# Staging and scheduling of the last expert's second-matrix chunks between the two MoE layers

A Trainium2 kernel in raw Bass, reviewed for correctness before it was run.

## The reference

~~~python
import numpy as np
import jax
import jax.numpy as jnp
def _softmax(x, axis=-1):
    return jax.nn.softmax(x, axis=axis)
def _gelu(x):
    return jax.nn.gelu(x, approximate=True)
def _silu(x):
    return jax.nn.silu(x)
def _sigmoid(x):
    return jax.nn.sigmoid(x)
def _layernorm(x, axis=-1, eps=1e-05):
    m = jnp.mean(x, axis=axis, keepdims=True)
    v = jnp.var(x, axis=axis, keepdims=True)
    return (x - m) / jnp.sqrt(v + eps)
def _scatter_add(tgt, idx, src, axis=0):
    return tgt.at[idx].add(src)
def _segment_sum(src, seg, n):
    return jax.ops.segment_sum(src, seg, n)
kernel_name = 'mk_xattn_ffn_d2_seqx_r4_0787e5'
def setup_inputs(seed: int=0):
    np.random.seed(seed)
    _w = jnp.asarray
    def _rec_inputs():
        import jax
        import jax.numpy as jnp
        _rk = jax.random.key(seed)
        x = -0.0002928 + 1 * jax.random.normal(jax.random.fold_in(_rk, 1), (2, 1024, 256), jnp.float32)
        _lenS = 1024 - jax.random.randint(jax.random.fold_in(_rk, 7), (2,), 0, max(1, 1024 // 4) + 1, jnp.int32)
        _lenS2 = 77 - jax.random.randint(jax.random.fold_in(_rk, 8), (2,), 0, max(1, 77 // 4) + 1, jnp.int32)
        _ctx_1024P = jax.random.normal(jax.random.fold_in(_rk, 11), (2, 16, 256), jnp.float32)
        _ctx_1024c = jax.random.dirichlet(jax.random.fold_in(_rk, 511), 0.3 * jnp.ones((16,), jnp.float32), (2, 77))
        _ctx_1024t = jnp.einsum('bsk,bkd->bsd', _ctx_1024c, _ctx_1024P)
        _ctx_1024t = _ctx_1024t * jax.lax.rsqrt(jnp.mean(jnp.square(_ctx_1024t)) + 1e-12) * 0.953939
        ctx_1024 = -1.39393e-06 + 0.999914 * (_ctx_1024t + 0.3 * jax.random.normal(jax.random.fold_in(_rk, 611), (2, 77, 256), jnp.float32))
        return (x, ctx_1024)
    x, ctx_1024 = _rec_inputs()
    def _L0_xattn_setup():
        import jax, jax.numpy as jnp
        import numpy as np
        EPS = 1e-06
        def rmsnorm(x, scale):
            ms = jnp.mean(jnp.square(x), axis=-1, keepdims=True)
            return x * jax.lax.rsqrt(ms + EPS) * scale
        key = jax.random.key(seed)
        ks = jax.random.split(key, 8)
        B, Q, K, D, H, DH = (2, 512, 512, 256, 16, 64)
        s = 1.0 / np.sqrt(D)
        return {'inputs_q': jax.random.normal(ks[0], (B, Q, D), jnp.float32), 'inputs_kv': jax.random.normal(ks[1], (B, K, D), jnp.float32), 'Wq': jax.random.normal(ks[2], (D, H, DH), jnp.float32) * s, 'Wk': jax.random.normal(ks[3], (D, H, DH), jnp.float32) * s, 'Wv': jax.random.normal(ks[4], (D, H, DH), jnp.float32) * s, 'scale_q': jnp.ones((DH,), jnp.float32), 'scale_k': jnp.ones((DH,), jnp.float32), 'Wo': jax.random.normal(ks[5], (H, DH, D), jnp.float32) * (1.0 / np.sqrt(H * DH)), 'bo': jnp.zeros((D,), jnp.float32)}
    _L0_xattn_all = _L0_xattn_setup()
    _L0_xattn_in = {k: v for k, v in _L0_xattn_all.items() if k in ('Wq', 'Wk', 'Wv', 'scale_q', 'scale_k', 'Wo', 'bo')}
    del _L0_xattn_all
    def _L0_ffn_setup():
        import jax, jax.numpy as jnp
        import numpy as np
        D, H, E, K = (256, 256, 8, 2)
        def _moe(x, router_w, w_in, b_in, w_out, b_out):
            B, S, Dm = x.shape
            T = B * S
            x2 = x.reshape(T, Dm)
            logits = x2 @ router_w
            probs = jax.nn.softmax(logits, axis=-1)
            top_p, top_e = jax.lax.top_k(probs, K)
            flat_e = top_e.reshape(-1)
            flat_p = top_p.reshape(-1)
            tok = jnp.repeat(jnp.arange(T), K)
            order = jnp.argsort(flat_e)
            se, sp, st = (flat_e[order], flat_p[order], tok[order])
            xd = x2[st]
            N = xd.shape[0]
            h = jnp.zeros((N, H), x.dtype)
            for e in range(E):
                m = (se == e)[:, None]
                h = h + jnp.where(m, jax.nn.gelu(xd @ w_in[e] + b_in[e]), 0.0)
            y = jnp.zeros((N, Dm), x.dtype)
            for e in range(E):
                m = (se == e)[:, None]
                y = y + jnp.where(m, h @ w_out[e] + b_out[e], 0.0)
            y = y * sp[:, None]
            out = jnp.zeros((T, Dm), x.dtype).at[st].add(y)
            return out.reshape(B, S, Dm)
        key = jax.random.key(seed)
        ks = jax.random.split(key, 5)
        s = lambda k, shape, scale: jax.random.normal(k, shape, dtype=jnp.float32) * scale
        return {'input_batch': s(ks[0], (2, 128, D), 1.0), 'router_w': s(ks[1], (D, E), D ** (-0.5)), 'w_in': s(ks[2], (E, D, H), D ** (-0.5)), 'b_in': jnp.zeros((E, H), jnp.float32), 'w_out': s(ks[3], (E, H, D), H ** (-0.5)), 'b_out': jnp.zeros((E, D), jnp.float32)}
    _L0_ffn_all = _L0_ffn_setup()
    _L0_ffn_in = {k: v for k, v in _L0_ffn_all.items() if k in ('router_w', 'w_in', 'b_in', 'w_out', 'b_out')}
    del _L0_ffn_all
    def _L1_xattn_setup():
        import jax, jax.numpy as jnp
        import numpy as np
        D1, D2, D3 = (256, 256, 256)
        key = jax.random.key(seed)
        k1, k2, kw, kb = jax.random.split(key, 4)
        x1 = jax.random.normal(k1, (8, 512, D1), dtype=jnp.float32)
        x2 = jax.random.normal(k2, (8, 512, D2), dtype=jnp.float32)
        bound = 1.0 / np.sqrt(D1 + D2)
        W = jax.random.uniform(kw, (D3, D1 + D2), minval=-bound, maxval=bound, dtype=jnp.float32)
        b = jax.random.uniform(kb, (D3,), minval=-bound, maxval=bound, dtype=jnp.float32)
        return {'x1': x1, 'x2': x2, 'W': W, 'b': b}
    _L1_xattn_all = _L1_xattn_setup()
    _L1_xattn_in = {k: v for k, v in _L1_xattn_all.items() if k in ('W', 'b')}
    del _L1_xattn_all
    def _L1_ffn_setup():
        import jax, jax.numpy as jnp
        import numpy as np
        B, S, D, H, E, K = (4, 512, 256, 1024, 8, 2)
        key = jax.random.key(seed)
        ks = jax.random.split(key, 7)
        s_d = 1.0 / np.sqrt(D)
        s_h = 1.0 / np.sqrt(H)
        return {'x': jax.random.normal(ks[0], (B, S, D), dtype=jnp.float32), 'router_w': jax.random.uniform(ks[1], (E, D), jnp.float32, -s_d, s_d), 'router_b': jax.random.uniform(ks[2], (E,), jnp.float32, -s_d, s_d), 'w1': jax.random.uniform(ks[3], (E, H, D), jnp.float32, -s_d, s_d), 'b1': jax.random.uniform(ks[4], (E, H), jnp.float32, -s_d, s_d), 'w2': jax.random.uniform(ks[5], (E, D, H), jnp.float32, -s_h, s_h), 'b2': jax.random.uniform(ks[6], (E, D), jnp.float32, -s_h, s_h)}
    _L1_ffn_all = _L1_ffn_setup()
    _L1_ffn_in = {k: v for k, v in _L1_ffn_all.items() if k in ('router_w', 'router_b', 'w1', 'b1', 'w2', 'b2')}
    del _L1_ffn_all
    return {'x': x, 'ctx_1024': ctx_1024, 'L0_xattn_Wq': _L0_xattn_in['Wq'], 'L0_xattn_Wk': _L0_xattn_in['Wk'], 'L0_xattn_Wv': _L0_xattn_in['Wv'], 'L0_xattn_scale_q': _L0_xattn_in['scale_q'], 'L0_xattn_scale_k': _L0_xattn_in['scale_k'], 'L0_xattn_Wo': _L0_xattn_in['Wo'], 'L0_xattn_bo': _L0_xattn_in['bo'], 'L0_ffn_router_w': _L0_ffn_in['router_w'], 'L0_ffn_w_in': _L0_ffn_in['w_in'], 'L0_ffn_b_in': _L0_ffn_in['b_in'], 'L0_ffn_w_out': _L0_ffn_in['w_out'], 'L0_ffn_b_out': _L0_ffn_in['b_out'], 'L1_xattn_W': _L1_xattn_in['W'], 'L1_xattn_b': _L1_xattn_in['b'], 'L1_ffn_router_w': _L1_ffn_in['router_w'], 'L1_ffn_router_b': _L1_ffn_in['router_b'], 'L1_ffn_w1': _L1_ffn_in['w1'], 'L1_ffn_b1': _L1_ffn_in['b1'], 'L1_ffn_w2': _L1_ffn_in['w2'], 'L1_ffn_b2': _L1_ffn_in['b2']}
def reference(x, ctx_1024, L0_xattn_Wq, L0_xattn_Wk, L0_xattn_Wv, L0_xattn_scale_q, L0_xattn_scale_k, L0_xattn_Wo, L0_xattn_bo, L0_ffn_router_w, L0_ffn_w_in, L0_ffn_b_in, L0_ffn_w_out, L0_ffn_b_out, L1_xattn_W, L1_xattn_b, L1_ffn_router_w, L1_ffn_router_b, L1_ffn_w1, L1_ffn_b1, L1_ffn_w2, L1_ffn_b2):
    import jax
    import jax.numpy as jnp
    def _L0_xattn_ref(inputs_q, inputs_kv, Wq, Wk, Wv, scale_q, scale_k, Wo, bo):
        import jax, jax.numpy as jnp
        import numpy as np
        EPS = 1e-06
        def rmsnorm(x, scale):
            ms = jnp.mean(jnp.square(x), axis=-1, keepdims=True)
            return x * jax.lax.rsqrt(ms + EPS) * scale
        softmax_axis = -1
        q = jnp.einsum('bqd,dhe->bqhe', inputs_q, Wq)
        k = jnp.einsum('bkd,dhe->bkhe', inputs_kv, Wk)
        v = jnp.einsum('bkd,dhe->bkhe', inputs_kv, Wv)
        q = rmsnorm(q, scale_q)
        k = rmsnorm(k, scale_k)
        q = q / jnp.sqrt(jnp.asarray(q.shape[-1], q.dtype))
        attn = jnp.einsum('bqhe,bkhe->bhqk', q, k)
        attn = jax.nn.softmax(attn, axis=softmax_axis)
        x = jnp.einsum('bhqk,bkhe->bqhe', attn, v)
        out = jnp.einsum('bqhe,hed->bqd', x, Wo) + bo
        return out
    def _L0_ffn_ref(input_batch, router_w, w_in, b_in, w_out, b_out):
        import jax, jax.numpy as jnp
        import numpy as np
        D, H, E, K = (256, 256, 8, 2)
        def _moe(x, router_w, w_in, b_in, w_out, b_out):
            B, S, Dm = x.shape
            T = B * S
            x2 = x.reshape(T, Dm)
            logits = x2 @ router_w
            probs = jax.nn.softmax(logits, axis=-1)
            top_p, top_e = jax.lax.top_k(probs, K)
            flat_e = top_e.reshape(-1)
            flat_p = top_p.reshape(-1)
            tok = jnp.repeat(jnp.arange(T), K)
            order = jnp.argsort(flat_e)
            se, sp, st = (flat_e[order], flat_p[order], tok[order])
            xd = x2[st]
            N = xd.shape[0]
            h = jnp.zeros((N, H), x.dtype)
            for e in range(E):
                m = (se == e)[:, None]
                h = h + jnp.where(m, jax.nn.gelu(xd @ w_in[e] + b_in[e]), 0.0)
            y = jnp.zeros((N, Dm), x.dtype)
            for e in range(E):
                m = (se == e)[:, None]
                y = y + jnp.where(m, h @ w_out[e] + b_out[e], 0.0)
            y = y * sp[:, None]
            out = jnp.zeros((T, Dm), x.dtype).at[st].add(y)
            return out.reshape(B, S, Dm)
        return _moe(input_batch, router_w, w_in, b_in, w_out, b_out)
    def _L1_xattn_ref(x1, x2, W, b):
        import jax, jax.numpy as jnp
        import numpy as np
        D1, D2, D3 = (256, 256, 256)
        d1 = x1.shape[-1]
        W1 = W[:, :d1]
        W2 = W[:, d1:]
        part1 = jnp.einsum('bld,ed->ble', x1, W1)
        part2 = jnp.einsum('bld,ed->be', x2, W2) / x2.shape[1]
        return part1 + part2[:, None, :] + b
    def _L1_ffn_ref(x, router_w, router_b, w1, b1, w2, b2):
        import jax, jax.numpy as jnp
        import numpy as np
        B, S, D, H, E, K = (4, 512, 256, 1024, 8, 2)
        Bx, Sx, Dx = x.shape
        x_flat = x.reshape(-1, Dx)
        logits = x_flat @ router_w.T + router_b
        probs = jax.nn.softmax(logits, axis=-1)
        topk_prob, topk_idx = jax.lax.top_k(probs, K)
        y = jnp.zeros_like(x_flat)
        for e in range(E):
            gate = jnp.sum(jnp.where(topk_idx == e, topk_prob, 0.0), axis=-1)
            h = jax.nn.gelu(x_flat @ w1[e].T + b1[e])
            out = h @ w2[e].T + b2[e]
            y = y + gate[:, None] * out
        return y.reshape(Bx, Sx, Dx)
    x = x + _L0_xattn_ref(_layernorm(x, axis=-1), ctx_1024, L0_xattn_Wq, L0_xattn_Wk, L0_xattn_Wv, L0_xattn_scale_q, L0_xattn_scale_k, L0_xattn_Wo, L0_xattn_bo)
    x = x + _L0_ffn_ref(_layernorm(x, axis=-1), L0_ffn_router_w, L0_ffn_w_in, L0_ffn_b_in, L0_ffn_w_out, L0_ffn_b_out)
    x = x + _L1_xattn_ref(_layernorm(x, axis=-1), ctx_1024, L1_xattn_W, L1_xattn_b)
    x = x + _L1_ffn_ref(_layernorm(x, axis=-1), L1_ffn_router_w, L1_ffn_router_b, L1_ffn_w1, L1_ffn_b1, L1_ffn_w2, L1_ffn_b2)
    return x
_drawn_inputs = setup_inputs
def setup_inputs(seed=0):
    import zlib
    import numpy as np
    out = dict(_drawn_inputs(seed))
    spreads = {'L0_xattn_scale_q': (1.0, 0.2),
     'L0_xattn_scale_k': (1.0, 0.2),
     'L0_xattn_bo': (0.0, 0.1),
     'L0_ffn_b_in': (0.0, 0.304),
     'L0_ffn_b_out': (0.0, 0.1)}
    factors = {'L1_xattn_b': 2.947, 'L1_ffn_router_b': 6.667, 'L1_ffn_b1': 8.0, 'L1_ffn_b2': 8.0}
    for name, (base, spread) in spreads.items():
        noise = np.random.default_rng([zlib.crc32(name.encode()), seed]).standard_normal(out[name].shape)
        drawn = base * np.exp(spread * noise) if base else spread * noise
        out[name] = jnp.asarray(drawn.astype(out[name].dtype))
    for name, factor in factors.items():
        out[name] = (out[name] * factor).astype(out[name].dtype)
    return out
~~~

## The kernel before

This version passed the check below.

Parts that the change does not touch are left out, as marked.

~~~python
import math
from contextlib import ExitStack
import concourse.bass as bass
from concourse import mybir
F32, F16, I32, U32 = mybir.dt.float32, mybir.dt.float16, mybir.dt.int32, mybir.dt.uint32
ALU = mybir.AluOpType
ACT = mybir.ActivationFunctionType
AX = mybir.AxisListType
P = 128
RSQRT_SEED = 0x5F3759DF
def product(shape):
    r = 1
    for n in shape:
        r *= n
    return r
def carve(region, at, shape, dt):
    size = 2 if dt == F16 else 4
    end = at + product(shape) * size
    v = region[:, at // 4:(end + 3) // 4]
    if dt != F32:
        v = v.bitcast(dt)
    if len(shape) > 1:
# ... lines 23 to 45 left out
def build(nc, x, ctx_t, wq, wk, wv, scale_q, scale_k, wo, bo, rw0, w_in0, b_in0, w_out0, b_out0,
          cw1_t, cw2_t, cb, rw1_t, rb1, w1_t, b1, w2_t, b2, out):
    T, D = x.shape
    DC = D // P
    NT = T // P
    NB = 2
    L = ctx_t.shape[1] // NB
    DH = scale_q.shape[0]
    HE = wq.shape[1]
    NH = HE // DH
    NP = NH // 2
    PW = 2 * L
    NS = NH * L
    KC = math.ceil(NS / P)
    E = rw0.shape[1]
    H0, H1 = b_in0.shape[1] * P // E, b1.shape[1] * P // E
    TILES = (1, 1)
    NSLOTS = [slots_of_tiles(2 * T, E, a) for a in TILES]
    NQS = [a * n for a, n in zip(TILES, NSLOTS)]
    LAG = 2
    WS = 64.0
    PS = 1024.0
    LN_EPS, RMS_EPS = 1e-5, 1e-6
    CH = 1024
    NEG = -3.0e38
    TO_SLOTS = 1.5 * (P << 23)
    ALMOST_HALF = P / 2 - 0.5
    VW_STEP = 4
    VW_STEPS = NB * math.ceil(L * NH / P) // VW_STEP
    with ExitStack() as ctx:
        def sb(name, shape, dt):
            return ctx.enter_context(nc.sbuf_tensor(name, shape, dt))
        sems = {}
        def sem(name):
            if name not in sems:
                sems[name] = ctx.enter_context(nc.semaphore(name))
# ... lines 82 to 84 left out
        WBR = sb("wb_region", [P, 8192], F32)
        X = sb("x_res", [P, NT, D], F32)
        SLR = sb("slot_region", [P, 4096], F32)
        STG = sb("staging", [P, 2, CH], F32)
# ... lines 89 to 92 left out
        PSUM = ctx.enter_context(nc.psum_tensor("banks", [P, 8, 512], F32))
# ... lines 94 to 123 left out
        rs, at = carve(W2R, at, [2, NH], F32)
        pt, _ = carve(SLR, 0, [2, 2, KC, P], F16)
        bo_row, at = carve(W2R, at, [D], F32)
        ident_f, at = carve(W2R, at, [P], F32)
# ... lines 128 to 155 left out
        rv = sb("rv", [P, 4, 2, 2], F32)
        heads = sb("heads", [P, max(4 * NH, 2 * max(NSLOTS))], F32)
        mxs = heads[:, 0:NH]
        rq = heads[:, NH:3 * NH].rearrange("p (b h) -> p b h", b=2)
# ... lines 160 to 163 left out
        back = lg[:, :, :].rearrange("p t e -> p (t e)")[:, 0:NQS[1]].bitcast(U32)
        expert = heads[:, 0:2 * max(NSLOTS)].bitcast(I32).rearrange("p (a s) -> p a s", a=2)
        ROW1 = 2 * D + 4
        rows_dram = [nc.dram_tensor("normed_rows", [T, 2 * D], F16).ap(),
                     nc.dram_tensor("gated_rows", [T, ROW1 // 2], U32).ap()]
        y_dram = nc.dram_tensor("sorted_y", [NQS[0] * P, D], F32).ap()
# ... lines 170 to 174 left out
                       rws[:, 1, :, :, :].rearrange("p a b c -> p (a b c)")))
        PRE = len(chunks)
        per = DC * H0
        for store, src in ((wb_in, w_in0), (wb_out, w_out0)):
            v = store.rearrange("p (e s n) -> p e s n", s=2, n=per)
            g = CH // per
            for e in range(0, E, g):
                chunks.append((src[e // g], v[:, e:e + g, 0, :], v[:, e:e + g, 1, :]))
        B_CH = len(chunks)
        per = DC * H1
        big = []
        for store, src in ((w1s, w1_t), (w2s, w2_t)):
            v = store.rearrange("p (e s n) -> p e s n", s=2, n=per)
            for e in range(E):
                for part in range(per // CH):
                    c = slice(part * CH, (part + 1) * CH)
                    big.append((e, (src[e, :, c], v[:, e, 0, c], v[:, e, 1, c])))
        A_CH = 16
        EARLY = 4
        own = A_CH - (B_CH - PRE)
        n = len(big) // 2
        big = big[:own] + big[n:n + EARLY] + big[own:n] + big[n + EARLY:]
        chunks += [c for e, c in big if e < E - 1] + [c for e, c in big if e == E - 1]
        NCH = len(chunks)
        LATE = 2 * (per // CH)
        WITH_SLOTS = range(PRE + A_CH, NCH - LATE)
        def by_pool(k):
            return 0 < k < WITH_SLOTS.start and k % 2 == 0
        def scaled(k):
            return sum(by_pool(n) for n in range(k + 1))
        spare, _ = carve(W2R, (E - 2) * 2 * CH * 4, [2, CH], F32)
        RINGED = range(PRE + A_CH + 2, NCH - LATE - 2)
        RIDES = {(4 if k < RINGED.stop else 6) + 2 * n: k for n, k in enumerate(WITH_SLOTS[EARLY:])}
        def raw(k):
            return spare[:, k % 2, :] if k in RINGED and k % 4 >= 2 else STG[:, k % 2, :]
        def staged(k):
            hi = chunks[k][1]
            v = raw(k)[:, 0:product(hi.shape[1:])]
            if len(hi.shape) == 3:
                v = v.rearrange("p (a b) -> p a b", a=hi.shape[1])
            return v
        moes = []
        for layer, (H, wa, wb, b_s) in enumerate(((H0, wb_in, wb_out, b_in0_s), (H1, w1s, w2s, b1_s))):
            m = Moe()
            m.H, m.HC, m.wa, m.wb, m.b = H, H // P, wa, wb, b_s
            m.A, m.NSLOT, m.NQ = TILES[layer], NSLOTS[layer], NQS[layer]
            m.SW = m.A * P
            m.RING, m.AHEAD, m.YB = ((8, 5, 6), (7, 4, 4))[layer]
            m.XB = (2, 3)[layer]
            m.xT, at = carve(SLR, 0, [m.XB, 2 * DC, m.SW], F16)
            m.rows, at = carve(SLR, at, [m.RING, m.A, (2 * D, ROW1)[layer]], F16)
            m.y, at = carve(SLR, at, [m.YB, m.A, D], F32)
            if layer == 0:
                m.g, at = carve(W1R, 65536 - 8192, [2, m.HC, m.SW], F32)
                m.hh, at = carve(W1R, at, [2, m.HC, m.SW], F16)
                m.hl, at = carve(W1R, at, [2, m.HC, m.SW], F16)
                w_first, at = carve(W1R, at, [2, 2 * DC * H0], F16)
                assert at <= 65536
                m.b2, _ = carve(W2R, 65536 - 8192, [E * D], F32)
            else:
                m.hh, at = carve(WBR, 0, [2, m.HC, m.SW], F16)
                m.hl, at = carve(WBR, at, [2, m.HC, m.SW], F16)
                m.g, at = carve(WBR, at, [2, m.HC, m.SW], F32)
                assert at <= 24576
                m.b2, _ = carve(WBR, 24576, [E * D], F32)
            moes.append(m)
        w_slot = STG[:, :, :].rearrange("p a b -> p (a b)").bitcast(F16).rearrange("p (s n) -> p s n", n=H1)
        NG_BUF = 3
        yg, at = carve(WBR, 0, [NG_BUF, 2, D], F32)
        ln2 = LayerNorm(2, sem, WBR, at, half(0, 0), D, NT)
        ln3 = LayerNorm(3, sem, WBR, ln2.end, half(1, 0), D, NT)
        onehot1, at = carve(SLR, 0, [NT, P, 2], F16)
        route1, at = carve(SLR, at, [1700], F32)
        second, at = carve(SLR, at, [NQS[1]], F32)
        slot_gates, at = carve(SLR, at, [NQS[1]], F32)
        assert ln3.end <= 24576 and at <= 16384
        token_gates = gates[:, :, :].rearrange("p c t -> p (c t)").rearrange("p (t c) -> p t c", c=2)
# ... lines 252 to 256 left out
        GP = 4
        groups = [(a, min(a + GP, KC)) for a in range(0, KC, GP)]
        NG = len(groups)
        score_banks = PSUM[:, 3:6, 0:6 * L].rearrange("p b (h k) -> p b h k", k=L)
        SSQ = bank[5][:, 320:320 + NH]
        LOG = [bank[5][:, 400:400 + E]] * 2
# ... lines 263 to 275 left out
        RANKS = bank[7][:, 128:128 + (NT + 1) * E].rearrange("p (t e) -> p t e", e=E)
        FULL = NP // 3
        LAST = slice(FULL * 6, NH)
        def slot_columns(m, j):
            return bank[7 * (j % 2)].bitcast(F16)[:, 0:2 * DC * m.SW].rearrange("p (c t) -> p c t", t=m.SW)
        def slot_banks(m, j):
            b = 5 if m.A == 2 else 5 + j % 2
            return PSUM[:, b:b + m.A, 0:D]
        def hidden(m, j):
            b = 1 + 2 * (j % 2)
            return PSUM[:, b:b + 2, :].rearrange("p b (c t) -> p (b c) t", t=m.SW)[:, 0:m.HC, :]
        def made(layer, n):
            return layer * NSLOTS[0] + n
        def up_done(layer, n):
            return (sem("half_up"), 2 * n) if layer else (sem("slot_h"), n)
        BY_PE = NT - 2
        LEAD = NT - 3
        def norm_turned(o, i):
            return sem(f"ln{o.n}_turned{i % 2}"), 16 * (i // 2 + 1)
        def turned(j):
            n = moes[1].XB
            first = (NT // 2, NT // 2, BY_PE // 2)[j % n]
            return sem(("ln0_turned0", "ln0_turned1", "ln1_turned0")[j % n]), 16 * (first + j // n + 1)
        def gathered(layer, j):
            k = j % moes[layer].RING
            first = TILES[0] * len(range(k, NSLOTS[0], moes[0].RING)) if layer and k < moes[0].RING else 0
            return sem(f"rows_gathered{k}"), 16 * (first + TILES[layer] * (j // moes[layer].RING + 1))
        pairs = rv[:, 0:2, :, :].rearrange("p n b k -> p (n b k)")
        rows2_rstd, rows2_off = pairs[:, 0:4], pairs[:, 4:8]
        pairs = mv[:, 0:2, :, :].rearrange("p n b k -> p (n b k)")
        rows2_mv = pairs.rearrange("p (b o k) -> p b o k", b=2, o=2)
        rows2_var = rv[:, 2, :, :].rearrange("p b k -> p (b k)")
        block = ctx.enter_context(nc.Block())
        @block.sync
        def _(sp):
            def load(dst, src, name):
                sp.dma_start(dst, src).then_inc(sem(name), 16)
            def stage(k):
                if k in RINGED:
                    if k < RINGED.start + 2:
                        sp.wait_ge(sem("attn_done"), NT)
                    else:
                        sp.wait_ge(sem(f"chunk_lo{k % 2}"), k // 2 - 1)
                elif k >= 2:
                    sp.wait_ge(sem(f"chunk_lo{k % 2}"), k // 2)
                    if k == RINGED.stop:
                        sp.wait_ge(sem(f"chunk_lo{1 - k % 2}"), k // 2 - 1)
                loaded = sem(f"chunk_loaded{k % 4}")
                src = chunks[k][0]
                if src is None:
                    n = DC * E
                    for layer, w in enumerate((rw0, rw1_t)):
                        sp.dma_start(STG[:, k % 2, layer * n:(layer + 1) * n].rearrange("p (c e) -> p c e", c=DC),
                                     w.rearrange("(c p) e -> p c e", p=P)).then_inc(
                            loaded if layer else sem("router_loaded"), 16)
                    return
                dst = raw(k)[:, 0:product(src.shape[1:])]
                if len(src.shape) == 3:
                    dst = dst.rearrange("p (a b) -> p a b", a=src.shape[1])
                sp.dma_start(dst, src).then_inc(loaded, 16)
            def turn_norm(o, i):
                sp.wait_ge(o.lo, i + 1)
                if i >= 2:
                    sp.wait_ge(sem("logits_done" if o.n else "q_done"), i - 1)
                sp.dma_start(o.xT[:, i % 2], o.rows[:, i % 2, :], transpose=True).then_inc(norm_turned(o, i)[0], 16)
            q4 = NT // 4
            xv = x.rearrange("(t p) d -> p t d", p=P)
            load(ctx_s, ctx_t.rearrange("(c p) n -> p c n", p=P), "ctx_loaded")
            load(wk_s, wk.rearrange("(c p) n -> p c n", p=P), "wk_loaded")
            load(X[:, 0:q4, :], xv[:, 0:q4, :], "x_loaded0")
            load(wv_s, wv.rearrange("(c p) n -> p c n", p=P), "wv_loaded")
            stage(0)
            stage(1)
            load(wo_s, wo.rearrange("(j p) n -> p j n", p=P), "wo_loaded")
            for h in range(2):
                load(sks[h * DH:(h + 1) * DH, 0:1], scale_q.rearrange("(e o) -> e o", o=1), "scales_loaded")
                load(sks[h * DH:(h + 1) * DH, 1:2], scale_k.rearrange("(e o) -> e o", o=1), "scales_loaded")
            turn_norm(ln0, 0)
            sp.wait_ge(sem("bo_zeroed"), 1)
            load(bo_row[NS % P:NS % P + 1, :], bo.rearrange("(o n) -> o n", o=1), "bo_loaded")
            load(cw2, cw2_t.rearrange("(c p) n -> p c n", p=P), "cw2_loaded")
            for b in range(NB):
                load(cb_s[:, b, :], cb.partition_broadcast(P), "cb_loaded")
            for g in range(1, 4):
                load(X[:, g * q4:(g + 1) * q4, :], xv[:, g * q4:(g + 1) * q4, :], f"x_loaded{g}")
            stage(2)
            turn_norm(ln0, 1)
            stage(3)
            load(b_in0_s[:, :], b_in0, "b_in0_loaded")
            load(b1_s[:, :], b1, "b1_loaded")
            load(rbb[:, :], rb1.partition_broadcast(P), "rb_loaded")
            for i in range(2, 5):
                turn_norm(ln0, i)
            sp.wait_ge(sem("vw_done"), NB * KC)
            rows_v = [r.rearrange("(t p) d -> t p d", p=P) for r in rows_dram]
            def keep_rows(o, i):
                sp.wait_ge(o.lo, i + 1)
                kept = rows_v[0][i] if o.n == 1 else rows_v[1][i, :, 0:D].bitcast(F16)
                sp.dma_start(kept, o.rows[:, i % 2, :]).then_inc(sem(f"rows_kept{o.n}_{i % 2}"), 16)
            stage(PRE)
            stage(PRE + 1)
            turn_norm(ln0, 5)
            for i in range(NT):
                if i + 6 < NT:
                    turn_norm(ln0, i + 6)
                keep_rows(ln1, i)
                if i < BY_PE:
                    turn_norm(ln1, i)
                stage(PRE + 2 + i)
            yv = y_dram.rearrange("(j a p) d -> j p a d", a=TILES[0], p=P)
            def keep_y(j):
                sp.wait_ge(sem("y_ready"), j + 1)
                sp.dma_start(yv[j], moes[0].y[:, j % moes[0].YB]).then_inc(sem(f"y_kept0_{j % moes[0].YB}"), 16)
            for k in RINGED[0:2]:
                stage(k)
            load(moes[0].b2, b_out0.partition_broadcast(P), "b2_loaded0")
            for j in range(NSLOTS[0] + 4):
                if j + 4 in RIDES:
                    if j < 8:
                        sp.wait_ge(sem("slot_tr"), j + 1)
                    stage(RIDES[j + 4])
                elif j in (NSLOTS[0] - 3, NSLOTS[0] - 1):
                    stage(NCH - LATE + (j > NSLOTS[0] - 3))
                if j >= 4:
                    keep_y(j - 4)
            for k in range(NCH - LATE + 2, NCH):
                stage(k)
            for i in range(NT):
                keep_rows(ln3, i)
                if i == 0:
                    load(moes[1].b2, b2.partition_broadcast(P), "b2_loaded1")
            ov = out[1:T + 1, :].rearrange("(t p) d -> p t d", p=P)
            sp.wait_ge(sem("linear_added"), NT)
            for t in (slice(0, NT // 2), slice(NT // 2, NT)):
                sp.dma_start(ov[:, t, :], X[:, t, :]).then_inc(sem("residual_out"), 16)
            sp.wait_ge(sem("gates_ready"), 2)
            sp.dma_start(rows_v[1][:, :, D:D + 2].bitcast(F32).rearrange("t p k -> p t k"), token_gates).then_inc(sem("gates_kept"), 16)
            sp.wait_ge(sem("gates_kept"), 16)
            m = moes[1]
            for j in range(m.NSLOT):
                sp.wait_ge(*gathered(1, j))
                if j >= m.XB:
                    sp.wait_ge(*up_done(1, j - m.XB + 1))
                sp.dma_start(m.xT[:, j % m.XB, :, :], m.rows[:, j % m.RING, 0, 0:2 * D],
                             transpose=True).then_inc(turned(j)[0], 16)
            sp.wait_ge(sem("y_scattered"), 16 * NSLOTS[1])
        @block.gpsimd
        def _(pool):
            g = nc.gpsimd
            chain = [0]
            def link(ins):
                chain[0] += 1
                ins.then_inc(sem("pool_chain"), 1)
                pool.wait_ge(sem("pool_chain"), chain[0])
            link(g.memset(neghalf[:, :], -0.5))
            flat = head_sum.rearrange("p j h -> p (j h)")
            link(g.memset(flat, 0.0))
            link(g.memset(flat[0:DH, 0:NP * NH:NH + 2], 1.0))
            g.memset(flat[DH:P, 1:NP * NH:NH + 2], 1.0).then_inc(sem("heads_ready"), 1)
            pool.wait_ge(sem("heads_ready"), 1)
# ... lines 436 to 473 left out
            g.iota(iota_r[:, :, :], pattern=[[1, P], [0, 2]], base=0, channel_multiplier=0,
                   allow_small_or_imprecise_dtypes=True).then_inc(sem("consts_ready"), 1)
            def split_lo(k):
                pool.wait_ge(sem("chunk_scaled"), scaled(k))
                g.tensor_tensor(chunks[k][2], staged(k), chunks[k][1], ALU.subtract).then_inc(sem(f"chunk_lo{k % 2}"), 1)
# ... lines 479 to 504 left out
            for s in range(NT + 9):
# ... lines 506 to 512 left out
                if 0 < s < PRE and s % 2 == 0:
                    split_lo(s)
                if 0 <= s - 4 < NT:
                    norm_weights(s - 4)
                if 0 <= s - 6 < NT and s >= NT + 2:
                    rstd(ln1, s - 6)
                if 0 <= s - 6 < NT and (PRE + s - 6) % 2 == 0:
                    split_lo(PRE + s - 6)
            def gather_rows(layer, j):
                m = moes[layer]
                for a in range(m.A):
                    if j >= m.RING and layer == 0:
                        pool.wait_ge(sem("slot_tr"), j - m.RING + 1)
                    elif j >= m.RING:
                        pool.wait_ge(sem("slot_gated"), j - m.RING + 1)
                        pool.wait_ge(*turned(j - m.RING))
# ... lines 529 to 552 left out
                        pool.wait_ge(sem(f"y_kept0_{b}"), 16 * len(range(b, m.NSLOT, m.YB)))
            def gather_y(layer, i, ring):
                n = ring.shape[1]
                for c in range(2):
                    if i >= n:
                        pool.wait_ge(sem(f"y_used{layer}"), 2 * (i - n) + c + 1)
                    g.indirect_dma_start(
                        out=ring[:, i % n, c, :], out_offset=None, in_=y_dram,
                        in_offset=bass.IndirectOffsetOnAxis(ap=slots[:, i, c:c + 1], axis=0)).then_inc(
                        sem(f"y_gathered{layer}_{i % n}"), 16)
            def scatter_y(j):
                m = moes[1]
                pool.wait_ge(sem("y_gated"), j + 1)
                if j == 0:
                    pool.wait_ge(sem("residual_out"), 2 * 16)
                else:
                    pool.wait_ge(sem("y_scattered"), 16 * j)
                g.indirect_dma_start(
                    out=out, out_offset=bass.IndirectOffsetOnAxis(ap=back[:, j:j + 1], axis=0),
                    in_=m.y[:, j % m.YB, 0, :], in_offset=None, compute_op=ALU.add).then_inc(sem("y_scattered"), 16)
            slot_rows(0)
            for s in range(NT + 5):
                if s < NT:
                    gather_y(0, s, yg)
                if s >= 2:
                    power(s - 2)
            g.iota(behind, pattern=[[P, NQS[1]]], base=T + 1, channel_multiplier=1,
                   allow_small_or_imprecise_dtypes=True).then_inc(sem("behind_ready"), 1)
            slot_rows(1)
        @block.scalar
        def _(act):
            s_ = nc.scalar
            def split_hi(k):
                act.wait_ge(sem(f"chunk_loaded{k % 4}"), 16 * (k // 4 + 1))
                if chunks[k][0] is None:
                    act.wait_ge(sem("router_loaded"), 16)
                s_.activation(chunks[k][1], staged(k), ACT.Copy, scale=WS).then_inc(sem(f"chunk_hi{k % 2}"), 1)
                if by_pool(k):
                    act.wait_ge(sem(f"chunk_hi{k % 2}"), k // 2 + 1)
                    s_.activation(staged(k), staged(k), ACT.Copy, scale=WS).then_inc(sem("chunk_scaled"), 1)
            for g, js in enumerate(trios):
                act.wait_ge(sem("k_done"), g + 1)
                s_.activation(ksq[:, js[0]:js[-1] + 1, :], k_home[g][:, 0:len(js) * PW].rearrange(
                    "p (j c) -> p j c", c=PW), ACT.Square).then_inc(sem("k_sq"), 1)
            def norm(o, i):
                if o.n == 0:
                    act.wait_ge(sem("x_rstd"), i // (NT // 4) + 1)
                else:
                    act.wait_ge(o.rstd, i + 1)
                if i >= 2:
                    act.wait_ge(o.lo, i - 1)
                r = rv[:, o.n, i % 2, :] if o.n else x_rv[:, i, :]
                s_.activation(o.full32[:, i % 2, :], X[:, i, :], ACT.Identity, bias=r[:, 1:2], scale=r[:, 0:1]).then_inc(
                    o.full, 1)
            def norm_hi(o, i):
                act.wait_ge(o.full, i + 1)
                if i >= 2:
                    if o.n < 2:
                        act.wait_ge(*norm_turned(o, i - 2))
                    else:
                        act.wait_ge(o.tr, i - 1)
                    if o.n in (1, 3):
                        act.wait_ge(sem(f"rows_kept{o.n}_{i % 2}"), 16 * (i // 2))
                s_.activation(o.rows[:, i % 2, 0:D], o.full32[:, i % 2, :], ACT.Copy).then_inc(o.hi, 1)
            norm(ln0, 0)
            norm_hi(ln0, 0)
            for k in range(2):
                split_hi(k)
            act.wait_ge(sem("zt_zeroed"), 1)
            for g, js in enumerate(trios):
# ... lines 623 to 672 left out
            for s in range(NT + 9):
# ... lines 674 to 677 left out
                if 0 <= s - 5 < LEAD:
                    pt_hi(s - 5, 0)
                    pt_hi(s - 5, 1)
                elif LEAD <= s - 5 < NT:
                    pt_hi(s - 5, 2)
                if BY_PE <= s - 7 < NT:
# ... lines 684 to 688 left out
                if 0 <= s - 6 < NT:
                    split_hi(PRE + s - 6)
                if 2 <= s < NT:
                    norm(ln0, s)
# ... lines 693 to 703 left out
                if 2 <= s < PRE:
                    split_hi(s)
            def route(layer):
                act.wait_ge(sem("route_shift"), 2 * layer + 1)
                r = routes[layer]
                s_.activation(r[:, 7 * P:7 * P + NT * E], r[:, 0:NT * E], ACT.Exp).then_inc(sem("route_exp"), 1)
                act.wait_ge(sem("route_shift"), 2 * layer + 2)
                s_.activation(r[:, 1104:1104 + NT], r[:, 1152:1152 + NT], ACT.Exp).then_inc(sem("route_exp"), 1)
            def slot_cols(j):
                m = moes[0]
                act.wait_ge(sem("slot_tr"), j + 1)
                if j >= 2:
                    act.wait_ge(*up_done(0, j - 1))
                s_.activation(m.xT[:, j % 2], slot_columns(m, j), ACT.Copy).then_inc(sem("slot_cols"), 1)
            def gelu(layer, j):
                m = moes[layer]
                v = m.g[:, j % 2]
                act.wait_ge(sem("h_biased"), made(layer, j + 1))
                s_.activation(v, v, ACT.Gelu_apprx_tanh).then_inc(sem("gelu"), 1)
                act.wait_ge(sem("gelu"), made(layer, j + 1))
                if j >= 2:
                    act.wait_ge(sem("slot_y"), made(layer, j - 1))
                s_.activation(m.hh[:, j % 2], v, ACT.Copy).then_inc(sem("h_hi"), 1)
            route(0)
            for k in WITH_SLOTS[0:EARLY]:
                split_hi(k)
            act.wait_ge(sem("routed"), 1)
            for s in range(NSLOTS[0] + 1):
                if s < NSLOTS[0]:
                    slot_cols(s)
                if s in RIDES:
                    split_hi(RIDES[s])
                if s >= 1:
                    gelu(0, s - 1)
            act.wait_ge(sem("y_ready"), made(0, NSLOTS[0]))
            for k in range(NCH - LATE, NCH - LATE + 2):
                split_hi(k)
            for s in range(NT + 7):
                if 0 <= s - 2 < 2:
                    split_hi(NCH - LATE + s)
                if 0 <= s - 5 < NT:
                    norm_later(ln3, s - 5, s - 2)
                if 0 <= s - 2 < NT:
                    norm_later(ln2, s - 2, s - 2)
                if 0 <= s - 3 < NT:
                    columns(ln2, s - 3, "linear_done")
                if 0 <= s - 5 < NT:
                    norm_hi(ln3, s - 5)
                if 0 <= s - 2 < NT:
                    norm_hi(ln2, s - 2)
                if 0 <= s - 6 < NT:
                    columns(ln3, s - 6, "logits_done", NT)
            route(1)
            def gate(j):
                m = moes[1]
                act.wait_ge(sem("y_ready"), made(1, j + 1))
                v = m.y[:, j % m.YB, 0, :]
                s_.activation(v, v, ACT.Copy, scale=slot_gates[:, j:j + 1]).then_inc(sem("y_gated"), 1)
            n = NSLOTS[1]
            for j in range(n + LAG + 1):
                if j >= LAG + 1 and j != n:
                    gate(j - LAG - 1)
                if j == n - 1:
                    gate(j - LAG)
                if j < n:
                    gelu(1, j)
        @block.vector
        def _(dve):
            v = nc.vector
            chain = [0]
            def link(ins):
                chain[0] += 1
                ins.then_inc(sem("dve_chain"), 1)
# ... lines 777 to 855 left out
            def k_lo():
                for h in range(2):
                    dve.wait_ge(sem("kb_hi"), h + 1)
                    rows = slice(h * DH, (h + 1) * DH)
                    v.tensor_tensor(kbl[rows, :, :, h, :], kf[rows].rearrange("p j (b k) -> p j b k", b=NB),
                                    kbh[rows, :, :, h, :], ALU.subtract).then_inc(sem("kb_ready"), 1)
            def split_lo(k):
                dve.wait_ge(sem(f"chunk_hi{k % 2}"), k // 2 + 1)
                if k >= WITH_SLOTS.start and k % 2 == 0:
# ... lines 865 to 921 left out
            for s in range(NT + 9):
# ... lines 923 to 947 left out
                if s == 0:
                    split_lo(0)
                    split_lo(1)
                if 2 <= s < NT:
                    norm_lo(ln0, s)
# ... lines 953 to 966 left out
                if s == 3:
                    split_lo(3)
                if 0 <= s - 6 < NT and (PRE + s - 6) % 2:
                    split_lo(PRE + s - 6)
            def route(layer):
                r = routes[layer]
                NQ, NSLOT = NQS[layer], NSLOTS[layer]
# ... lines 974 to 1109 left out
            def slots_of_first():
                for k in WITH_SLOTS[0:EARLY]:
                    split_lo(k)
                for b in range(2):
                    dve.wait_ge(sem(f"chunk_lo{b}"), B_CH // 2)
                dve.wait_ge(sem("b_in0_loaded"), 16)
                dve.wait_ge(sem("b2_loaded0"), 16)
                n = NSLOTS[0]
                for s in range(n + LAG + 2):
                    if 0 <= s - LAG - 2 < n:
# ... lines 1120 to 1127 left out
                    if s - 1 in RIDES:
                        split_lo(RIDES[s - 1])
            def slots_of_last():
                dve.wait_ge(sem("b1_loaded"), 16)
                dve.wait_ge(sem("b2_loaded1"), 16)
                for b in range(2):
                    dve.wait_ge(sem(f"chunk_lo{b}"), NCH // 2)
                n = NSLOTS[1]
                for s in range(-1, n + LAG + 1):
                    if 0 <= s - LAG - 1 < n and s != n:
                        slot_out(1, s - LAG - 1)
                    if s == n - 1:
                        slot_lo(1, s - 1)
                        slot_out(1, s - LAG)
                    if s + 1 == 0:
                        expert_at(0)
                        for a in range(2):
                            slot_weights(0, a)
                        slot_gate(0)
                    elif s + 1 < n:
                        slot_gate(s + 1)
                        expert_at(s + 1)
                        for a in range(2):
                            slot_weights(s + 1, a)
                    if 0 <= s < n:
                        slot_bias(1, s)
                    if 0 <= s - 1 < n and s != n - 1:
                        slot_lo(1, s - 1)
            def add_linear(i):
                dve.wait_ge(ln2.full, i + 1)
                dve.wait_ge(sem("linear_done"), i + 1)
                v.scalar_tensor_tensor(out=X[:, i, :], in0=c_ps[i % 2], scalar=1.0 / WS, in1=X[:, i, :],
                                       op0=ALU.mult, op1=ALU.add).then_inc(sem("linear_added"), 1)
            route(0)
            slots_of_first()
            for k in range(NCH - LATE, NCH - LATE + 2):
                split_lo(k)
            for s in range(NT + 9):
                a, b = s - 2, s - 5
                if 0 <= a < NT:
                    dve.wait_ge(sem(f"y_gathered0_{a % NG_BUF}"), 32 * (a // NG_BUF + 1))
                    v.scalar_tensor_tensor(out=X[:, a, :], in0=yg[:, a % NG_BUF, 0, :], scalar=gates[:, 0, a:a + 1],
                                           in1=X[:, a, :], op0=ALU.mult, op1=ALU.add).then_inc(sem("y_used0"), 1)
                if 0 <= b < NT:
                    add_linear(b)
                if 0 <= a < NT:
                    dve.wait_ge(sem("y_used0"), 2 * a + 1)
                    v.scalar_tensor_tensor(out=X[:, a, :], in0=yg[:, a % NG_BUF, 1, :], scalar=gates[:, 1, a:a + 1],
                                           in1=X[:, a, :], op0=ALU.mult, op1=ALU.add).then_inc(sem("y_used0"), 1)
                if 0 <= b < NT:
                    dve.wait_ge(sem("linear_added"), b + 1)
                    stat_b = mark(v.bn_stats(st6[:, ln3.n, :], X[:, b, :]))
                if 0 <= a < NT:
                    dve.wait_ge(sem("y_used0"), 2 * a + 2)
                    stat_a = mark(v.bn_stats(st6[:, ln2.n, :], X[:, a, :]))
                n = s - 2
                if 0 <= n < NT + 3:
                    if 0 <= b - 2:
                        dve.wait_ge(ln3.full, b - 1)
                    if 0 <= a - 2:
                        dve.wait_ge(ln2.full, min(NT, a - 1))
                    own = rows2_mv[:, n % 2]
                    if 0 <= b < NT:
                        dve.wait_ge(sem("dve_chain"), stat_b)
                        stat_b = mark(v.bn_aggr(own[:, 1, :], st6[:, ln3.n, :]))
                    if 0 <= a < NT:
                        dve.wait_ge(sem("dve_chain"), stat_a)
                        stat_a = mark(v.bn_aggr(own[:, 0, :], st6[:, ln2.n, :]))
                    dve.wait_ge(sem("dve_chain"), chain[0])
                    if n >= 2:
                        dve.wait_ge(sem("powers"), n - 1)
                    v.tensor_scalar_add(rows2_var[:, 2 * (n % 2):2 * (n % 2) + 2], own[:, :, 1], LN_EPS).then_inc(
                        sem("variances"), 1)
                if 0 <= s - 2 < 2:
                    split_lo(NCH - LATE + s)
                if 0 <= s - 3 < NT:
                    norm_lo(ln2, s - 3)
                if 0 <= s - 6 < NT:
                    norm_lo(ln3, s - 6)
                if 0 <= n < NT + 3:
                    dve.wait_ge(sem("powers"), n + 1)
                    k = 2 * (n % 2)
                    v.scalar_tensor_tensor(out=rows2_off[:, k:k + 2], in0=own[:, :, 0], scalar=-1.0,
                                           in1=rows2_rstd[:, k:k + 2], op0=ALU.mult, op1=ALU.mult).then_inc(
                        sem("offsets"), 1)
                if 0 <= s - 9 < NT:
                    logits(1, s - 9)
            route(1)
            slots_of_last()
        @block.tensor
        def _(pe):
            t = nc.tensor
            def mm(o, a, b, start, stop):
                return t.matmul(o, a, b, start=start, stop=stop)
            def three(o, ah, al, bh, bl, first, last):
                mm(o, ah, bh, first, False)
                mm(o, ah, bl, False, False)
                return mm(o, al, bh, False, last)
            pe.wait_ge(sem("ctx_loaded"), 16)
            pe.wait_ge(sem("wk_loaded"), 16)
            pe.wait_ge(sem("heads_ready"), 1)
            def idle_work(count):
                for _ in range(count):
                    mm(bank[2], ident_h[:, :], wc[:, 0, :, :].rearrange("p a d -> p (a d)"), True, True)
            def projected(home, w, done):
                for js in trios:
                    for j in js:
                        for dc in range(DC):
# ... lines 1236 to 1243 left out
            last.then_inc(sem("k_ssq"), 1)
            pe.wait_ge(sem("wv_loaded"), 16)
            projected(v_home, wv_s, "vt_done")
            pe.wait_ge(sem("k_copied"), len(trios))
# ... lines 1248 to 1378 left out
            def route(layer):
# ... lines 1380 to 1392 left out
                NQ = NQS[layer]
# ... lines 1394 to 1407 left out
            weights_at = {}
            def slot_tr(layer, j):
                m = moes[layer]
                pe.wait_ge(*gathered(layer, j))
# ... lines 1412 to 1414 left out
                for a in range(m.A):
                    for c in range(2 * DC):
                        last = t.transpose(cols[:, c, a * P:(a + 1) * P], m.rows[:, j % m.RING, a, c * P:(c + 1) * P],
                                           ident_h[:, :])
                last.then_inc(sem("slot_tr"), 1)
            def slot_up_first(j):
                m = moes[0]
# ... lines 1422 to 1463 left out
            def slots_of(layer):
                m = moes[layer]
                n = m.NSLOT
                pe.wait_ge(sem("routed"), layer + 1)
                chunks_in = B_CH if layer == 0 else NCH
                pe.wait_ge(sem("chunk_lo0"), chunks_in // 2)
                pe.wait_ge(sem("chunk_lo1"), chunks_in // 2)
                for s in range(n + LAG + 1):
                    if s < n:
                        weights_at[s] = pe.value_load(expert[0:1, 1, s:s + 1], min_val=0, max_val=(E - 1) * 2 * DC * m.H)
                        if layer == 0:
                            slot_tr(layer, s)
                    early = layer == 1 and s == n
                    if early:
# ... lines 1478 to 1508 left out
def kernel(**inputs):
# ... lines 1510 to 1513 left out
    D = a["x"].shape[-1]
    P_ = 128
    E = a["L0_ffn_b_in"].shape[0]
# ... lines 1517 to 1548 left out
    args = [nc.dram_tensor(k, v.shape, mybir.dt.from_np(v.dtype), kind="ExternalInput").ap() for k, v in arrays.items()]
    T = arrays["x"].shape[0]
    rows = 1 + T + slots_of_tiles(2 * T, E, 1) * P
    out = nc.dram_tensor("out", (rows, D), F32, kind="ExternalOutput").ap()
# ... lines 1553 to 1556 left out
~~~

## The change

The last four weight chunks, those of expert 7 of the second MoE layer, used to pass two at a time through the two staging buffers, so the second pair was fetched late and split inside the following norm loop. The change gives the second pair its own landing place, `in_rows`, which is the first layer's row ring in the slot region once PE has transposed the rows out of it. Those two loads can then start while the last slots are still being computed. All four chunks are split into hi and lo right after the first layer ends, before the norm loop begins. The semaphores `wk_loaded` and `wv_loaded`, idle since the start of the kernel, count the two new loads.

~~~diff
--- before.py
+++ after.py
@@ -204,9 +204,16 @@
             return sum(by_pool(n) for n in range(k + 1))
         spare, _ = carve(W2R, (E - 2) * 2 * CH * 4, [2, CH], F32)
         RINGED = range(PRE + A_CH + 2, NCH - LATE - 2)
         RIDES = {(4 if k < RINGED.stop else 6) + 2 * n: k for n, k in enumerate(WITH_SLOTS[EARLY:])}
+        in_rows = SLR[:, 512:512 + 2 * CH].rearrange("p (a n) -> p a n", a=2)
+        def loading(k):
+            if k >= NCH - 2:
+                return sem(("wk_loaded", "wv_loaded")[k % 2]), 2 * 16
+            return sem(f"chunk_loaded{k % 4}"), 16 * (k // 4 + 1)
         def raw(k):
+            if k >= NCH - 2:
+                return in_rows[:, k % 2, :]
             return spare[:, k % 2, :] if k in RINGED and k % 4 >= 2 else STG[:, k % 2, :]
         def staged(k):
             hi = chunks[k][1]
             v = raw(k)[:, 0:product(hi.shape[1:])]
@@ -310,18 +317,20 @@
         def _(sp):
             def load(dst, src, name):
                 sp.dma_start(dst, src).then_inc(sem(name), 16)
             def stage(k):
-                if k in RINGED:
+                if k >= NCH - 2:
+                    sp.wait_ge(sem("slot_tr"), NSLOTS[0] - 3 * (NCH - 1 - k))
+                elif k in RINGED:
                     if k < RINGED.start + 2:
                         sp.wait_ge(sem("attn_done"), NT)
                     else:
                         sp.wait_ge(sem(f"chunk_lo{k % 2}"), k // 2 - 1)
                 elif k >= 2:
                     sp.wait_ge(sem(f"chunk_lo{k % 2}"), k // 2)
                     if k == RINGED.stop:
                         sp.wait_ge(sem(f"chunk_lo{1 - k % 2}"), k // 2 - 1)
-                loaded = sem(f"chunk_loaded{k % 4}")
+                loaded = loading(k)[0]
                 src = chunks[k][0]
                 if src is None:
                     n = DC * E
                     for layer, w in enumerate((rw0, rw1_t)):
@@ -393,14 +402,17 @@
                 if j + 4 in RIDES:
                     if j < 8:
                         sp.wait_ge(sem("slot_tr"), j + 1)
                     stage(RIDES[j + 4])
-                elif j in (NSLOTS[0] - 3, NSLOTS[0] - 1):
-                    stage(NCH - LATE + (j > NSLOTS[0] - 3))
+                elif j == NSLOTS[0] - 4:
+                    stage(NCH - 2)
+                elif j == NSLOTS[0] - 3:
+                    stage(NCH - LATE)
+                elif j == NSLOTS[0] - 1:
+                    stage(NCH - 1)
+                    stage(NCH - LATE + 1)
                 if j >= 4:
                     keep_y(j - 4)
-            for k in range(NCH - LATE + 2, NCH):
-                stage(k)
             for i in range(NT):
                 keep_rows(ln3, i)
                 if i == 0:
                     load(moes[1].b2, b2.partition_broadcast(P), "b2_loaded1")
@@ -582,9 +594,9 @@
         @block.scalar
         def _(act):
             s_ = nc.scalar
             def split_hi(k):
-                act.wait_ge(sem(f"chunk_loaded{k % 4}"), 16 * (k // 4 + 1))
+                act.wait_ge(*loading(k))
                 if chunks[k][0] is None:
                     act.wait_ge(sem("router_loaded"), 16)
                 s_.activation(chunks[k][1], staged(k), ACT.Copy, scale=WS).then_inc(sem(f"chunk_hi{k % 2}"), 1)
                 if by_pool(k):
@@ -735,13 +747,11 @@
                     split_hi(RIDES[s])
                 if s >= 1:
                     gelu(0, s - 1)
             act.wait_ge(sem("y_ready"), made(0, NSLOTS[0]))
-            for k in range(NCH - LATE, NCH - LATE + 2):
+            for k in range(NCH - LATE, NCH):
                 split_hi(k)
             for s in range(NT + 7):
-                if 0 <= s - 2 < 2:
-                    split_hi(NCH - LATE + s)
                 if 0 <= s - 5 < NT:
                     norm_later(ln3, s - 5, s - 2)
                 if 0 <= s - 2 < NT:
                     norm_later(ln2, s - 2, s - 2)
@@ -1159,9 +1169,9 @@
                 v.scalar_tensor_tensor(out=X[:, i, :], in0=c_ps[i % 2], scalar=1.0 / WS, in1=X[:, i, :],
                                        op0=ALU.mult, op1=ALU.add).then_inc(sem("linear_added"), 1)
             route(0)
             slots_of_first()
-            for k in range(NCH - LATE, NCH - LATE + 2):
+            for k in range(NCH - LATE, NCH):
                 split_lo(k)
             for s in range(NT + 9):
                 a, b = s - 2, s - 5
                 if 0 <= a < NT:
@@ -1197,10 +1207,8 @@
                     if n >= 2:
                         dve.wait_ge(sem("powers"), n - 1)
                     v.tensor_scalar_add(rows2_var[:, 2 * (n % 2):2 * (n % 2) + 2], own[:, :, 1], LN_EPS).then_inc(
                         sem("variances"), 1)
-                if 0 <= s - 2 < 2:
-                    split_lo(NCH - LATE + s)
                 if 0 <= s - 3 < NT:
                     norm_lo(ln2, s - 3)
                 if 0 <= s - 6 < NT:
                     norm_lo(ln3, s - 6)
~~~

## The check

The check is the build for the chip, then a run in the instruction-level simulator with its race detector on. The run must end, and the outputs must be finite and agree with the reference within bounds. The ways it can end:

A. it passes
B. a data race: two accesses to the same memory (SBUF, PSUM or DRAM) that nothing orders, a PSUM bank conflict among them
C. a semaphore race: a wait that different increments can meet, or an increment or clear that is not ordered with a wait and can change what the wait sees
D. deadlock or hang: instructions wait on each other for ever, whether the build finds the cycle, the simulator stops, or the run times out
E. NaN or inf turns up in an output or on the way
F. wrong values: finite, but they differ from the reference by more than the check allows
G. a read of memory that was never written or still holds another tile's data, or an access out of bounds
H. the build refuses the kernel: no space, an operand or instruction that the hardware rules do not allow, or a check of the builder such as low-precision accumulation
I. the chip stops the program with an error

## The review, before the run

Numbers used: T=2048, NT=16, PRE=4, B_CH=12, NCH=44, LATE=4, WITH_SLOTS=20..39, RINGED=22..37. `slots_of_tiles` is not shown. Its likely value is 39 slots, and 40 is also tested below.

**Least trusted: `in_rows` over live ring entries.**
- Layer 0 lays SLR out as xT at bytes 0..2048 (2·4·128·2), rows at 2048..10240 (8·512·2) and y from 10240. `SLR[:, 512:512 + 2 * CH]` is bytes 2048..10240, exactly the row ring. Half 0 is ring entries 0..3 and half 1 is entries 4..7.
- Chunk 42 waits for `slot_tr` ≥ 36. Slots 36, 37 and 38 remain, in entries 4, 5 and 6, and slot 35 was the last user of entry 3. With 40 slots the wait is 37 and entries 5..7 remain.
- Chunk 43 waits for every slot.
- `slot_tr` sits on the last transpose of a slot, and PE waits `gathered` before it. Gather write, PE read and new DMA write are therefore ordered. Only layer 0 increments `slot_tr`.

**Next users of those bytes.**
- `onehot1` (0..8192) and `route1` (8192..14992) belong to route(1). On DVE, route(1) and logits(1, ·) come after split_lo(43).
- ACT's read is covered because split_lo waits `chunk_hi`.
- Pool's layer-1 gathers follow routing. Its `behind` iota follows the `power` loop, which is fed by DVE work issued after the splits.

**Semaphores.**
- `wk_loaded` and `wv_loaded` each get one earlier 16, which PE waits for at the start. The new loads are issued after PE's `slot_tr`, so the old ≥16 waits cannot be met by the new increments. ACT's ≥32 needs both.
- The separate semaphores are needed: chunk 42 may be in flight with chunk 38, and both would use `chunk_loaded2`. Chunks 43 and 39 likewise share `chunk_loaded3`.
- Chunk 40 still waits `chunk_loaded0` ≥ 176, which is 11 loads.
- `chunk_lo0` and `chunk_lo1` still end at 22, which PE and DVE await before layer 1.

**SP order and deadlock.**
- Rides fall at j=0,2,…,26,30,32. The new branches at j=35, 36 and 38 do not collide with them.
- At j=35 SP blocks on `slot_tr` 36 before keep_y(31). With YB=6, keep_y(31) is needed by slot_out(37), which comes well after transpose 35.
- At j=38 SP blocks on `slot_tr` 39 before keep_y(34). The last slot_out, 38, needs keep_y(32), issued at j=36. No cycle.
- stage(40) and stage(41) wait for the lo of chunks 38 and 39, done on DVE at s=35 and s=37. Neither depends on the blocked stores.
- ACT waits `y_ready` 39 and then the four loads. DVE waits `chunk_hi`. SP needs neither of them after stage(41) to keep the last y tiles.

**Destinations of the earlier split.** Chunks 42 and 43 are w2 of expert 7, W2R bytes 57344..65536. That is exactly layer 0's `b2`, whose last reader is slot_out. ACT's `y_ready` wait, `made(0, NSLOTS[0])`, comes after it, and DVE's splits wait for the `chunk_hi` that ACT raises behind that wait. Chunks 40 and 41 go over layer 0's `g`, `hh`, `hl` and `w_first`, as before.

**Waits that SP dropped.** SP no longer waits on `chunk_lo` for chunks 40 and 41 before `keep_rows(ln3, i)`. That call and the layer-1 `b2` load are covered by `o.lo`, which DVE raises after all four splits. STG is reused as `w_slot` only after `chunk_lo` reaches 22 on both parities.

**Shapes and numerics.** Each half is [P, 1024] F32, fully written by a [P, 1024] source and fully read. The scale and hi/lo split are unchanged, so values should be the same. No PSUM bank is touched.

**Not visible.** The hidden lines in DVE's split_lo, the exact slot count, and where `behind` lives. None appears able to break the ordering above.

Chances: A 91%, B 3%, C 2%, D 2%, E 0.3%, F 1%, G 0.4%, H 0.2%, I 0.1%.

Forecast: A.

## The result

The version passed the check. It also gave the right result on a Trainium2 chip.

## An earlier try

An earlier version of this change failed with a semaphore race:

~~~text
SemaphoreRace: SP (I-339) increments semaphore 141:chunk_loaded2 from 160 to 176 and is not ordered after Activation (I-2361)'s wait for it >= 160, which can be met by SP (I-325) (incremented it to 160) and also by this update: on hardware the wait may pass after either.
~~~

From that version to this one:

~~~diff
--- before.py
+++ after.py
@@ -200,18 +200,22 @@
         WITH_SLOTS = range(PRE + A_CH, NCH - LATE)
         def by_pool(k):
             return 0 < k < WITH_SLOTS.start and k % 2 == 0
         def scaled(k):
             return sum(by_pool(n) for n in range(k + 1))
         spare, _ = carve(W2R, (E - 2) * 2 * CH * 4, [2, CH], F32)
         RINGED = range(PRE + A_CH + 2, NCH - LATE - 2)
         RIDES = {(4 if k < RINGED.stop else 6) + 2 * n: k for n, k in enumerate(WITH_SLOTS[EARLY:])}
         in_rows = SLR[:, 512:512 + 2 * CH].rearrange("p (a n) -> p a n", a=2)
+        def loading(k):
+            if k >= NCH - 2:
+                return sem(("wk_loaded", "wv_loaded")[k % 2]), 2 * 16
+            return sem(f"chunk_loaded{k % 4}"), 16 * (k // 4 + 1)
         def raw(k):
             if k >= NCH - 2:
                 return in_rows[:, k % 2, :]
             return spare[:, k % 2, :] if k in RINGED and k % 4 >= 2 else STG[:, k % 2, :]
         def staged(k):
             hi = chunks[k][1]
             v = raw(k)[:, 0:product(hi.shape[1:])]
             if len(hi.shape) == 3:
                 v = v.rearrange("p (a b) -> p a b", a=hi.shape[1])
@@ -319,19 +323,19 @@
                 elif k in RINGED:
                     if k < RINGED.start + 2:
                         sp.wait_ge(sem("attn_done"), NT)
                     else:
                         sp.wait_ge(sem(f"chunk_lo{k % 2}"), k // 2 - 1)
                 elif k >= 2:
                     sp.wait_ge(sem(f"chunk_lo{k % 2}"), k // 2)
                     if k == RINGED.stop:
                         sp.wait_ge(sem(f"chunk_lo{1 - k % 2}"), k // 2 - 1)
-                loaded = sem(f"chunk_loaded{k % 4}")
+                loaded = loading(k)[0]
                 src = chunks[k][0]
                 if src is None:
                     n = DC * E
                     for layer, w in enumerate((rw0, rw1_t)):
                         sp.dma_start(STG[:, k % 2, layer * n:(layer + 1) * n].rearrange("p (c e) -> p c e", c=DC),
                                      w.rearrange("(c p) e -> p c e", p=P)).then_inc(
                             loaded if layer else sem("router_loaded"), 16)
                     return
                 dst = raw(k)[:, 0:product(src.shape[1:])]
@@ -585,19 +589,19 @@
                 if s >= 2:
                     power(s - 2)
             g.iota(behind, pattern=[[P, NQS[1]]], base=T + 1, channel_multiplier=1,
                    allow_small_or_imprecise_dtypes=True).then_inc(sem("behind_ready"), 1)
             slot_rows(1)
         @block.scalar
         def _(act):
             s_ = nc.scalar
             def split_hi(k):
-                act.wait_ge(sem(f"chunk_loaded{k % 4}"), 16 * (k // 4 + 1))
+                act.wait_ge(*loading(k))
                 if chunks[k][0] is None:
                     act.wait_ge(sem("router_loaded"), 16)
                 s_.activation(chunks[k][1], staged(k), ACT.Copy, scale=WS).then_inc(sem(f"chunk_hi{k % 2}"), 1)
                 if by_pool(k):
                     act.wait_ge(sem(f"chunk_hi{k % 2}"), k // 2 + 1)
                     s_.activation(staged(k), staged(k), ACT.Copy, scale=WS).then_inc(sem("chunk_scaled"), 1)
             for g, js in enumerate(trios):
                 act.wait_ge(sem("k_done"), g + 1)
                 s_.activation(ksq[:, js[0]:js[-1] + 1, :], k_home[g][:, 0:len(js) * PW].rearrange(
~~~

## Which parts matter

Each of these was run through the same check:

- the change without its part at lines 314 to 314 (from `if k in RINGED:`) of the kernel before: deadlocked ("DeadlockException: Deadlock detected! / simulate(): machine quiescent with 29 timeline(s) still parked — deadlock: /   core 0 I-12706: parked on DeviceAcquire { device: Engine { engine: PE, component: WAIT_STAGE }, role: OTHER, parts: DeviceParts { mask: 65535, mode: 0 } }")
- the change without its part at lines 586 to 586 (from `act.wait_ge(sem(f"chunk_loaded{k % 4}"), 16 * (k // 4 + 1))`) of the kernel before: deadlocked ("DeadlockException: Deadlock detected! / simulate(): machine quiescent with 37 timeline(s) still parked — deadlock: /   core 0 I-12706: parked on DeviceAcquire { device: Engine { engine: PE, component: WAIT_STAGE }, role: OTHER, parts: DeviceParts { mask: 65535, mode: 0 } }")

## Why

**The landing place.** `in_rows` is `SLR[:, 512:512 + 2 * CH]`, bytes 2048 to 10240. Layer 0 carves `m.xT` as 2·4·128·2 = 2048 bytes, then `m.rows` as 8·512·2 = 8192 bytes, so the new view is exactly the row ring. `m.y` begins at 10240 and is untouched while SP still stores from it.

Three things order the reuse. The gather ends before PE's `pe.wait_ge(*gathered(layer, j))`, the last transpose raises `slot_tr`, and SP then passes `sp.wait_ge(sem("slot_tr"), NSLOTS[0] - 3 * (NCH - 1 - k))`. With 39 slots, chunk 42 waits for 36, and slots 36, 37 and 38 live in entries 4, 5 and 6. Half 0 covers entries 0 to 3, so it is free. Chunk 43 waits for all slots. By this count a 4 in place of the 3 would leave slot 35, in entry 3, under the incoming load (not run). The 3 also depends on the slot count: 41 slots would put slot 40 in entry 0 (not run).

**That wait is also what keeps SP moving.** In SP's code `stage(NCH - 2)` stands at `j == NSLOTS[0] - 4`, before `stage(NCH - LATE)` at the next trip. Without the new branch, chunk 42 falls to `sp.wait_ge(sem(f"chunk_lo{k % 2}"), k // 2)`, which is `chunk_lo0` ≥ 21. The 21st increment is the lo half of chunk 40, whose load SP issues only later in the same stream. SP waits for its own later instruction. The run without this part deadlocked. The printed tail shows only a parked PE, so the SP cycle comes from the code.

**The load semaphores.** The earlier try counted chunks 38 and 42 on `chunk_loaded2`: 16·(38//4+1) = 160 and 16·(42//4+1) = 176. These are the two values in the tool's message. The wait in front of chunk 42's load was on PE's progress, and nothing made SP wait for ACT to pass chunk 38's wait. ACT's wait for 160 could then be met in part by chunk 42's increments.

`loading(k)` moves the two loads to `wk_loaded` and `wv_loaded`. Each held 16 from its first load, and PE waited for that 16 before any `slot_tr` increment. The new increments come after SP's wait on `slot_tr`, so the old waits cannot be met by them. ACT's wait for 32 needs both loads.

**The two sides must agree.** SP takes its semaphore from `loading(k)[0]` and ACT waits on `loading(k)`. With ACT left on the old line, `split_hi(42)` waits for `chunk_loaded2` ≥ 176, while that semaphore stops at 160. No instruction can release it, and that run deadlocked.

**Destinations.** Chunks 42 and 43 write W2R bytes 57344 to 65536, where layer 0's `b2` lies. ACT first waits for `y_ready` at `made(0, NSLOTS[0])`, and DVE's splits wait for the `chunk_hi` that ACT raises behind that wait. The bytes of `in_rows` next serve `onehot1` and `route1`. DVE's `logits(1, ...)` and `route(1)` come after its splits, which waited for ACT's.

**Not settled.** The tool named only `chunk_loaded2`; whether chunks 39 and 43 would also have raced on `chunk_loaded3` was not run. The slot count of 39 is inferred, because `slots_of_tiles` is left out.

## On a chip

This version also gave the right result on a Trainium2 chip, so the pass does not rest on the simulator alone, though one right result does not show every DMA timing. The Trainium skill's page "DMA: Bandwidth & Descriptors" reports stale data on trn2 when two DMAs in flight shared one semaphore, so the earlier try's fault could be real there; no chip run of that try is shown.

## The review in hindsight

The forecast was right. The deciding step was "chunk 42 may be in flight with chunk 38, and both would use `chunk_loaded2`": the earlier try failed on exactly that semaphore, at 160 and 176. The byte count that places `in_rows` over the ring, with slots 36 to 38 in entries 4 to 6, agrees with the pass.

The review closed the deadlock question on the new code by checking SP's blocked stores and the splits. It used the `slot_tr` wait to protect the ring, to order the reused semaphores and as a point where SP blocks, but did not point out that the old wait would have stopped SP before chunk 40's load. That is a gap in explanation, with no effect on the forecast.

## What to carry to other kernels

When a load is moved earlier, check whether another load on the same semaphore can still be in flight with an unpassed wait; if so, give it its own semaphore or order it after that wait. Before reusing an idle semaphore, check that its old waits are ordered before the new increments and that the new wait counts the old ones. Change the increment and the wait together, and recheck every wait the moved load inherits: one that depends on a load now later in the same queue deadlocks.
